# A change to a kernel

A Trainium2 kernel in raw Bass. Each change is traced through the code before it is run; then its result is given, and at the end why.

## The kernel

This version passes the check below. Parts that the changes do not touch are left out, as marked.

~~~python
from contextlib import ExitStack
import numpy as np
import concourse.bass as bass
from concourse import mybir
F32 = mybir.dt.float32
BF16 = mybir.dt.bfloat16
F32R = mybir.dt.float32r
I32 = mybir.dt.int32
U32 = mybir.dt.uint32
U8 = mybir.dt.uint8
ALU = mybir.AluOpType
ACT = mybir.ActivationFunctionType
AX = mybir.AxisListType
P = 128
B, S, D = 16, 256, 256
NCTX, DC = 120, 192
LANES = S // P
TILES = B * LANES
DK = D // P
# ... lines 20 to 31 left out
        self.sem, self.base = sem, 0
    def count(self, n):
        return self.base + n + 1
class Chain:
    def __init__(self, eng, sem):
        self.eng, self.sem, self.n = eng, sem, 0
# ... lines 38 to 44 left out
    def link(self, instruction):
        self.n += 1
        instruction.then_inc(self.sem, 1)
        self.eng.wait_ge(self.sem, self.n)
# ... lines 49 to 52 left out
        held, held_for_one = ctx.enter_context(ExitStack()), ctx.enter_context(ExitStack())
        held_long = ctx.enter_context(ExitStack())
        for lifetime, stage in stages:
# ... lines 56 to 70 left out
class Whole:
    def __init__(self, nc, io, out, ctx):
        self.nc, self.io, self.out = nc, io, out
        self.x_res = ctx.enter_context(nc.sbuf_tensor("x_res", [P, TILES + 1, D], F32))
        self.ident = ctx.enter_context(nc.sbuf_tensor("ident", [P, P], F32))
# ... lines 76 to 84 left out
        self.held = {}
        self.ctx = ctx
        self.chains = {e: ctx.enter_context(nc.semaphore(f"{e}_chain")) for e in ("dve", "pool", "act")}
    def counter(self, name):
        if name not in self.counters:
            self.counters[name] = Counter(self.ctx.enter_context(self.nc.semaphore(name)))
        return self.counters[name]
    def lane(self, s):
        return self.psum[:, 4 * s:4 * s + 4, :]
# ... lines 94 to 103 left out
        w.counter(name).base = HEAD_START
# ... lines 105 to 111 left out
            sp.dma_start(w.ident[:, :], w.io["ident"]).then_inc(first_loaded.sem, 16)
# ... lines 113 to 122 left out
def layernorm_rstd(pool, w, chain, u, s):
    pool.wait_ge(w.counter("stats_ready").sem, w.counter("stats_ready").count(u))
    chain.link(pool.tensor_tensor(w.rstd[:, s:s + 1], w.mean_var[:, s, 1:2], w.eps[:, 0:1], ALU.add))
    pool.tensor_tensor(w.rstd[:, s:s + 1], w.rstd[:, s:s + 1], w.neg_half[:, 0:1],
                       ALU.pow).then_inc(w.counter("rstd_ready").sem, 1)
# ... lines 128 to 133 left out
        last = pe.transpose(bank[:, k * P:(k + 1) * P], xn[:, k * P:(k + 1) * P], ident)
# ... lines 135 to 137 left out
STATE_AT = {name: n for n, name in enumerate(STATE_PARTS)}
HALF_D = D // 2
SPARE = 4 * B * NCTX
def place_states(nc, w, ctx):
    w.held["states"] = ctx.enter_context(nc.sbuf_tensor("ssm_states", [P, len(STATE_PARTS), HALF_D], F32))
def place_powers(nc, w, ctx):
    w.held["powers"] = ctx.enter_context(nc.sbuf_tensor("powers", [P, DK, TILES * P], F32))
    w.held["spare"] = ctx.enter_context(nc.sbuf_tensor("spare", [P, SPARE], F32))
def state(w, name, upto=None):
    first = STATE_AT[name]
# ... lines 148 to 151 left out
    states, io = w.held["states"], w.io
    dt_loaded, loaded = w.counter("dt_loaded"), w.counter("states_loaded")
# ... lines 154 to 157 left out
    for part in ("a_re", "a_im", "c_re", "c_im"):
# ... lines 159 to 174 left out
    link = chain.link
    loaded, dt_ready = w.counter("states_loaded"), w.counter("dt_ready")
# ... lines 177 to 184 left out
    turn = state(w, "sin")
# ... lines 186 to 195 left out
    link = chain.link
# ... lines 197 to 206 left out
    link = chain.link
# ... lines 208 to 244 left out
def power_table(w, far):
    first = TILES * P // 2 if far else 0
# ... lines 247 to 249 left out
    link = chain.link
# ... lines 251 to 280 left out
def attention_and_int8_stage(nc, w, ctx):
# ... lines 282 to 287 left out
    io = w.io
    def sb(name, shape, dt=F32):
        return ctx.enter_context(nc.sbuf_tensor(f"{tag}_{name}", shape, dt))
# ... lines 291 to 299 left out
    is_low = sb("is_low", [2, 1])
    ones_r = sb("ones_r", [P, P], F32R)
# ... lines 302 to 332 left out
    sig = w.counter
# ... lines 334 to 336 left out
        sig(n) for n in ("ctx_copied", "k_psum", "k_ready", "v_psum", "v_ready"))
# ... lines 338 to 340 left out
    normalised, rows_split = sig("normalised"), sig("rows_split")
# ... lines 342 to 364 left out
    with nc.allow_non_contiguous_dma(reason="rows of a weight for each part"), nc.Block() as block:
# ... lines 366 to 419 left out
        def _(dve):
# ... lines 421 to 423 left out
            def prepare_weight8():
# ... lines 425 to 436 left out
                dve.engine_nop().then_inc(w8_quantised.sem, 1)
# ... lines 438 to 441 left out
            def split_bias_row():
# ... lines 443 to 449 left out
                dve.engine_nop().then_inc(rows_split.sem, 1)
            def turn(t, s, batch, exists):
# ... lines 452 to 463 left out
                if exists(3):
                    dve.wait_ge(scores_psum.sem, scores_psum.count(t + 3))
                    chain.link(dve.tensor_reduce(top[:, :, :], scores, AX.X, ALU.max))
                    dve.tensor_tensor(prob[:, p, :, :, :], scores,
                                      top[:, :, :].unsqueeze(3).to_broadcast(all_keys),
                                      ALU.subtract).then_inc(shifted.sem, 1)
# ... lines 470 to 483 left out
                if exists(3):
# ... lines 485 to 487 left out
                    dve.tensor_tensor(prob[:, p, :, :, :], prob[:, p, :, :, :],
                                      total[:, :, :].unsqueeze(3).to_broadcast(all_keys),
                                      ALU.mult).then_inc(normalised.sem, 1)
                if exists(5):
                    layernorm_apply(dve, w, xn[:, p, :], t + 5, p).then_inc(xn_ready.sem, 1)
                if exists(2):
# ... lines 494 to 496 left out
                    dve.engine_nop().then_inc(x_updated.sem, 1)
# ... lines 498 to 514 left out
        def _(act):
# ... lines 516 to 518 left out
            def turn(t, s, batch, exists):
# ... lines 520 to 552 left out
                if s == 0 and exists(4):
                    act.wait_ge(k_psum.sem, k_psum.count(batch + 2))
# ... lines 555 to 557 left out
                if s == 1 and exists(3):
                    act.wait_ge(v_psum.sem, v_psum.count(batch + 2))
# ... lines 560 to 564 left out
        def _(pe):
# ... lines 566 to 576 left out
            def turn(t, s, batch, exists):
                if exists(3):
                    if s == 1:
                        pe.wait_ge(k_ready.sem, k_ready.count(batch + 2))
# ... lines 581 to 589 left out
                if exists(2):
                    pe.wait_ge(normalised.sem, normalised.count(t + 2))
# ... lines 592 to 598 left out
                if exists(4):
                    pe.wait_ge(xn_ready.sem, xn_ready.count(t + 4))
                    transpose_tile(pe, w, xn[:, s, :], w.psum[:, xn_t_bank, :],
                                   w.ident[:, :]).then_inc(xn_t_psum.sem, 1)
                if exists(0):
                    pe.wait_ge(scaled_ready.sem, scaled_ready.count(t))
                if s == 0 and exists(4):
                    pe.wait_ge(ctx_copied.sem, ctx_copied.count(batch + 2))
# ... lines 607 to 617 left out
                if exists(2):
                    if s == 0:
                        pe.wait_ge(v_ready.sem, v_ready.count(batch + 1))
# ... lines 621 to 667 left out
    rest_loaded.base = 64
# ... lines 669 to 674 left out
def narrow_heads_stage(tag, q_w, k_w, v_w, o_w, o_b, q_b, k_b, v_b):
# ... lines 676 to 680 left out
    pair = rows // dim
    cols = parts * pair
    scale = float(dim) ** -0.5
    def place(nc, w, ctx):
        def sb(name, shape, dt=F32):
            return ctx.enter_context(nc.sbuf_tensor(f"{tag}_{name}", shape, dt))
# ... lines 687 to 694 left out
        w.held[tag] = (wq, wk, wv, wo, rows_2, ctx_t, bq, bk, 16 * 9)
    def issue(sp, w):
        io = w.io
        wq, wk, wv, wo, rows_2, ctx_t, bq, bk, _ = w.held[tag]
        loaded = w.counter(f"{tag}_weights_loaded")
# ... lines 700 to 703 left out
        sp.dma_start(rows_2[:, 0, :], io[o_b].partition_broadcast(2)).then_inc(loaded.sem, 16)
        sp.dma_start(rows_2[:, 1, :], io[v_b].partition_broadcast(2)).then_inc(loaded.sem, 16)
# ... lines 706 to 709 left out
    def stage(nc, w, ctx):
        def sb(name, shape, dt=F32):
            return ctx.enter_context(nc.sbuf_tensor(f"{tag}_{name}", shape, dt))
        wq, wk, wv, wo, rows_2, ctx_t, bq, bk, all_loaded = w.held[tag]
        loaded = w.counter(f"{tag}_weights_loaded")
        rows_high = sb("rows_high", [2, 2, D], F32R)
        row_parts = sb("row_parts", [P, 2, D], F32R)
        is_low = sb("is_low", [2, 1])
        ones_r = sb("ones_r", [P, P], F32R)
# ... lines 719 to 732 left out
        prob = sb("prob", [P, LANES, parts, groups, pair, NCTX])
# ... lines 734 to 736 left out
        sig = w.counter
# ... lines 738 to 747 left out
        out_psum, x_updated = sig("out_psum"), sig("x_updated")
        scores = w.psum[:, 0:groups, 0:cols * NCTX].rearrange("p r (k j) -> p r k j", j=NCTX)
        prob_t_banks = (4, 5, 6, 4)
        q_cols = w.psum[:, 4, 0:inner]
# ... lines 752 to 762 stand in the diff
            for t in range(TILES - 4, TILES):
                turn(t, t % LANES, t // LANES, some(t))
        with nc.Block() as block:
            @block.sync
# ... lines 767 to 769 left out
            def _(pool):
# ... lines 771 to 773 left out
                def turn(t, s, batch, exists):
                    if s == 0:
                        chain.restart_always()
                    if s == 1 and exists(3):
                        if exists(1):
                            pool.wait_ge(v_psum.sem, v_psum.count(batch + 1))
# ... lines 780 to 785 stand in the diff
            def _(dve):
                chain = Chain(dve, w.chains["dve"])
                dve.wait_ge(loaded.sem, all_loaded)
                dve.tensor_scalar(is_low[:, :], w.ident[0:2, 1:2], -1.0, None, ALU.mult)
                dve.memset(row_parts[:, :, :].bitcast(F32), 0.0)
                dve.memset(top[:, :, :], 0.0)
                dve.tensor_copy(ones_r[:, :], w.ones[:, :])
                chain.link(dve.tensor_copy(rows_high[:, :, :], rows_2[:, :, :]))
                dve.scalar_tensor_tensor(row_parts[0:2, :, :], rows_high[:, :, :].bitcast(F32), is_low[:, :],
                                         rows_2[:, :, :], ALU.mult, ALU.add)
                dve.tensor_reduce(mask[:, :], w.ident[:, :].rearrange("p (r a e) -> p a r e", a=pair, e=dim),
                                  AX.XY, ALU.max)
                chain.link(dve.tensor_reduce(is_col[:, :], w.ident[:, :].rearrange("p (r k) -> p k r", k=rows)
                                             [:, 0:cols, :], AX.X, ALU.max))
                dve.tensor_tensor(bk_masked[:, :, :], bk[:, :].unsqueeze(2).to_broadcast([P, parts, pair]),
                                  mask[:, :].unsqueeze(1).to_broadcast([P, parts, pair]), ALU.mult)
# ... lines 802 to 804 left out
                dve.engine_nop().then_inc(tables_ready.sem, 1)
                def turn(t, s, batch, exists):
# ... lines 807 to 831 left out
                turns(dve, turn)
                chain.restart_always()
            @block.scalar
            def _(act):
                act.wait_ge(tables_ready.sem, tables_ready.count(0))
                act.wait_ge(v_cleared.sem, v_cleared.count(0))
                def keep_prob_t(u, r):
# ... lines 839 to 844 stand in the diff
                            keep_prob_t(t + 1, r)
                    if exists(2):
                        act.wait_ge(top_t_psum.sem, top_t_psum.count(t + 2))
                        act.activation(top_t[:, :], top_t_cols, ACT.Copy).then_inc(top_t_ready.sem, 1)
# ... lines 849 to 859 left out
                    if s == 1 and exists(3):
                        act.wait_ge(k_psum.sem, k_psum.count(batch + 2))
                        for m in range(parts):
                            for a in range(pair):
                                last = act.activation(k_t[:, m, a, :], kv_cols[:, m * NCTX:(m + 1) * NCTX],
# ... lines 865 to 870 stand in the diff
                            last = act.activation(q_t[:, m, :], q_cols[:, m * P:(m + 1) * P], ACT.Identity,
                                                  bias=bq[:, m:m + 1])
                        last.then_inc(q_ready.sem, 1)
# ... lines 874 to 877 left out
                    if s == 0 and exists(2):
                        act.wait_ge(v_psum.sem, v_psum.count(batch + 1))
                        for a in range(pair):
                            last = act.activation(
                                v[:, a, :].rearrange("j (g a e) -> j g a e", a=pair, e=dim)[:, :, a, :],
# ... lines 883 to 889 stand in the diff
                pe.wait_ge(tables_ready.sem, tables_ready.count(0))
                def turn(t, s, batch, exists):
                    if exists(2):
                        if s == 0:
                            pe.wait_ge(k_ready.sem, k_ready.count(batch + 1))
# ... lines 895 to 897 left out
                        for m in range(parts):
                            for r in range(groups):
                                here = slice(r * rows, (r + 1) * rows)
                                last = pe.matmul(w.psum[:, r, m * pair * NCTX:(m + 1) * pair * NCTX],
                                                 q_t[here, m, :], k_t[here, m, :, :], start=True, stop=True)
                        last.then_inc(scores_psum.sem, 1)
                    if exists(1):
                        pe.wait_ge(exped.sem, exped.count(t + 1))
                        if s == 1:
                            pe.wait_ge(v_ready.sem, v_ready.count(batch + 1))
# ... lines 908 to 916 left out
                    if s == 1 and exists(3):
                        pe.wait_ge(ctx_copied.sem, ctx_copied.count(batch + 2))
# ... lines 919 to 933 left out
                    if exists(2):
# ... lines 935 to 937 left out
                        pe.transpose(top_t_cols, top[:, :, :], w.ident[:, :]).then_inc(top_t_psum.sem, 1)
                    if exists(3):
                        pe.wait_ge(xn_ready.sem, xn_ready.count(t + 3))
                        transpose_tile(pe, w, xn[:, 1 - s, :], xn_t_cols, w.ident[:, :]).then_inc(xn_t_psum.sem, 1)
# ... lines 942 to 970 left out
                    if exists(1):
                        pe.wait_ge(prob_t_ready.sem, prob_t_ready.count((t + 1) * groups + 3))
                        for m in range(parts):
                            for a in range(pair):
                                for r in range(groups):
                                    here = slice(r * rows, (r + 1) * rows)
                                    first = m * P + r * rows
                                    last = pe.matmul(attn_cols[here, m * P:(m + 1) * P], v[:, a, first:first + rows],
                                                     prob_t[:, r, m * pair + a, :], start=(a == 0),
                                                     stop=(a == pair - 1))
                        pe.wait_ge(share_ready.sem, share_ready.count(t + 1))
                        for m in range(parts):
                            last = pe.transpose(share_cols[:, m * P:(m + 1) * P],
                                                share[:, m * heads // parts:(m + 1) * heads // parts, :], w.ident[:, :])
                        last.then_inc(share_psum.sem, 1)
                turns(pe, turn)
# ... lines 987 to 992 left out
    return place, issue, stage
EXPERTS = 16
PAIRS = EXPERTS // 2
CUTS = 4
# ... lines 997 to 1002 stand in the diff
        for k in range(DK):
# ... lines 1004 to 1023 stand in the diff
    xn_low = sb("xn_low", [P, LANES, DK, P], F32R)
    top = sb("top", [P, LANES])
    e = sb("e", [P, LANES, EXPERTS])
    total = sb("total", [P, LANES])
    best = sb("best", [P, LANES, 8])
    best_at = sb("best_at", [P, LANES, 8], U32)
    at = sb("at", [P, LANES, 2])
    pick = sb("pick", [P, LANES, 2, EXPERTS])
    weight = sb("weight", [P, LANES, EXPERTS])
    RING = 3
# ... lines 1034 to 1042 stand in the diff
    gate_psum, shifted, exped = sig("scores_psum"), sig("shifted"), sig("exped")
    weights_ready = sig("inverse_ready")
    expert_psum, gated_ready, gated_used = sig("expert_psum"), sig("gated_ready"), sig("gated_used")
    STATS_AT, NORM_AT, TURN_AT, GATE_AT, SHIFT_AT, EXP_AT, PICK_AT = 0, 0, 2, 3, 3, 4, 4
# ... lines 1047 to 1067 stand in the diff
                    prepare(i * LANES + s + 1, 1 - s)
            chain.restart_always()
# ... lines 1070 to 1076 stand in the diff
                chain.link(dve.tensor_reduce(top[:, s:s + 1], logits, AX.X, ALU.max))
                dve.tensor_scalar(e[:, s, :], logits, top[:, s:s + 1], None, ALU.subtract
                                  ).then_inc(shifted.sem, 1)
            def pick_two(u, s):
# ... lines 1081 to 1086 left out
                for n in range(2):
                    chain.link(dve.tensor_scalar(pick[:, s, n, :], iota[:, :], at[:, s, n:n + 1],
# ... lines 1089 to 1092 left out
            def add_pair(u, s, p):
                n = u * PAIRS + p
                if p > 0:
                    dve.wait_ge(gated_used.sem, gated_used.count(n - 1))
                dve.wait_ge(gated_ready.sem, gated_ready.count(n))
                slot = (s * PAIRS + p) % RING
                chain.link(dve.tensor_tensor(w.x_res[:, u, :], w.x_res[:, u, :], gated[:, slot, 0, :], ALU.add))
# ... lines 1100 to 1120 stand in the diff
                for s in range(LANES):
                    u = i * LANES + s
                    for p in range(PAIRS):
                        add_pair(u, s, p)
# ... lines 1125 to 1134 left out
        def _(act):
            def turned(u, s):
                act.wait_ge(xn_t_psum.sem, xn_t_psum.count(u))
                turned_xn = w.lane(s)[:, 0, 0:D].rearrange("p (k t) -> p k t", t=P)
                act.activation(xn_t[:, s, :, :], turned_xn, ACT.Copy)
                act.activation(xn_high[:, s, :, :], turned_xn, ACT.Copy).then_inc(xn_t_ready.sem, 1)
# ... lines 1141 to 1143 left out
            def gate_pair(u, s, p):
                n = u * PAIRS + p
                local = s * PAIRS + p
                act.wait_ge(expert_psum.sem, expert_psum.count(n))
                back = RING if local >= RING else local % RING + 1
                act.wait_ge(gated_used.sem, gated_used.count(n - back))
                for h in range(2):
                    x = 2 * p + h
                    last = act.activation(gated[:, local % RING, h, :],
                                          w.lane(s)[:, 1 + p % 3, h * D:(h + 1) * D], ACT.Relu,
# ... lines 1154 to 1163 stand in the diff
                    u = i * LANES + s
                    act.wait_ge(weights_ready.sem, weights_ready.count(u))
                    for p in range(PAIRS):
                        gate_pair(u, s, p)
                        if p == TURN_AT:
# ... lines 1169 to 1172 left out
        def _(pe):
            def normalised(u, s):
                pe.wait_ge(xn_ready.sem, xn_ready.count(u))
                transpose_tile(pe, w, xn[:, s, :], w.lane(s)[:, 0, :], w.ident[:, :]).then_inc(xn_t_psum.sem, 1)
            def logits(u, s):
                pe.wait_ge(xn_t_ready.sem, xn_t_ready.count(u))
                for k in range(DK):
# ... lines 1180 to 1217 stand in the diff
    chunk = 4 * NCTX
    chunks = B // 4
    KEYS = B * NCTX
    KT = KEYS // P
# ... lines 1222 to 1228 left out
    io = w.io
    def sb(name, shape, dt=F32):
        return ctx.enter_context(nc.sbuf_tensor(f"global_{name}", shape, dt))
# ... lines 1232 to 1251 left out
    sig = w.counter
    loaded, bout_loaded = sig("weights_loaded"), sig("bout_loaded")
# ... lines 1254 to 1258 left out
    scores_psum, bias_ready, exped = sig("scores_psum"), sig("shifted"), sig("exped")
    prob_t_psum, high_ready, low_ready = sig("prob_t_psum"), sig("prob_t_high_ready"), sig("prob_t_low_ready")
# ... lines 1261 to 1274 left out
    def looked_back(eng, event, n):
        if n >= 0:
            eng.wait_ge(event.sem, event.count(n))
    with nc.Block() as block:
        @block.sync
        def _(sp):
# ... lines 1281 to 1287 left out
            sp.dma_start(bout[:, :], io["L2_xattn_bout"].partition_broadcast(P)).then_inc(bout_loaded.sem, 16)
# ... lines 1289 to 1303 left out
        def _(dve):
# ... lines 1305 to 1317 left out
            for i in range(B):
                if i + 2 < B:
                    measure(i + 2)
                if i in KEYS_BEHIND:
# ... lines 1322 to 1324 left out
                    dve.tensor_tensor(k_low[:, keys], w.psum[:, c, 0:chunk], k_high[:, keys].bitcast(F32),
                                      ALU.subtract).then_inc(k_ready.sem, 1)
                if i == QUERIES_BEHIND:
                    looked_back(dve, q_high_ready, 0)
                    dve.tensor_tensor(q_low[:, 0, :], w.psum[:, 7, :], q_high[:, 0, :].bitcast(F32),
                                      ALU.subtract).then_inc(q_ready.sem, 1)
# ... lines 1331 to 1357 left out
        def _(pe):
            for i in range(B):
# ... lines 1360 to 1367 left out
                if i in KEYS_BEHIND:
                    c = KEYS_BEHIND[i]
                    if c == 0:
                        pe.wait_ge(loaded.sem, loaded.base + 16)
                        pe.wait_ge(kv_loaded.sem, kv_loaded.base + 32)
# ... lines 1373 to 1376 left out
                if i == QUERIES_BEHIND:
                    pe.wait_ge(wq_loaded.sem, wq_loaded.base + 16)
# ... lines 1379 to 1389 left out
    with nc.Block() as block:
        @block.sync
        def _(sp):
            for h in range(heads):
                part = slice(h * dim, (h + 1) * dim)
# ... lines 1395 to 1403 left out
                sp.dma_start(wo[:, :], io["L2_xattn_Wout"][part, :]).then_inc(wo_loaded.sem, 16)
# ... lines 1405 to 1424 left out
        def _(dve):
            chain = Chain(dve, w.chains["dve"])
            def low(dst, psum, high, high_is_ready, n, ready):
                dve.wait_ge(high_is_ready.sem, high_is_ready.count(n))
                dve.tensor_tensor(dst, psum, high.bitcast(F32), ALU.subtract).then_inc(ready.sem, 1)
            def maximum(n, j):
# ... lines 1431 to 1435 left out
                dve.tensor_scalar(bias[:, j % 2:j % 2 + 1], bias[:, j % 2:j % 2 + 1], -scale, None,
                                  ALU.mult).then_inc(bias_ready.sem, 1)
# ... lines 1438 to 1449 left out
            def sums(n, t):
                dve.wait_ge(exped.sem, exped.count((n * QT + QT) * chunks - 1))
                chain.link(dve.tensor_reduce(inverse[:, t % 2, :], part_sum[:, t % 2, :, :], AX.X, ALU.add))
                chain.link(dve.reciprocal(inverse[:, t % 2, :], inverse[:, t % 2, :]))
# ... lines 1454 to 1461 left out
            def head(h, first, last):
                chain.restart_always()
                for t in range(QUADS):
                    n = h * QUADS + t
                    before, after = not (first and t == 0), not (last and t == LAST)
                    turns_head = t == LAST and after
                    for j in range(QT):
                        if turns_head and j == 0:
                            for c in range(chunks):
# ... lines 1471 to 1480 stand in the diff
                            if k == 2 and before:
                                if first and t == 1:
                                    dve.wait_ge(bias_added.sem, bias_added.count(0))
# ... lines 1484 to 1503 left out
        def _(act):
# ... lines 1505 to 1518 left out
            def exponential(n, par, j, c):
                if c == 0:
                    act.wait_ge(bias_ready.sem, bias_ready.count(n * QT + j))
# ... lines 1522 to 1561 left out
        def _(pe):
            pe.wait_ge(loaded.sem, loaded.base + 16)
# ... lines 1564 to 1568 left out
            def keys(h, c, free):
                if c == 0:
                    pe.wait_ge(kv_loaded.sem, kv_loaded.base + 32 * h + 32)
# ... lines 1572 to 1588 left out
            def scores(n, par, j, new_keys=None, fresh=False):
# ... lines 1590 to 1592 left out
                for c in range(chunks):
# ... lines 1594 to 1597 left out
                    part = slice(c * chunk, (c + 1) * chunk)
                    three_passes(w.psum[:, c, 0:chunk], (q_high[:, par, tokens], q_low[:, par, tokens]),
                                 (k_high[:, part], k_low[:, part])).then_inc(scores_psum.sem, 1)
# ... lines 1601 to 1615 left out
            def head(h, first, last):
                for t in range(QUADS):
# ... lines 1618 to 1620 left out
                    for j in range(QT):
# ... lines 1622 to 1636 left out
                        if j == 2 and not (last and t >= LAST - 1):
# ... lines 1638 to 1643 left out
                            if t == LAST - 1:
                                pe.wait_ge(wq_loaded.sem, wq_loaded.base + 16 * h + 32)
                            queries(n + 2, (t + 2) % QUADS)
                        for k in shares[j]:
                            if t == 0 and k % 4 == 0:
                                pe.wait_ge(v_ready.sem, v_ready.count(h * QT + k // 4))
                            pe.wait_ge(low_ready.sem, low_ready.count(n * KT + k))
# ... lines 1651 to 1672 left out
                    if t == 0:
                        pe.wait_ge(wo_loaded.sem, wo_loaded.base + 16 * h + 16)
# ... lines 1675 to 1695 left out
SPARE_AT = {"transform": (0, 2560), "weight": (2560, 3072), "bias": (3072, 3328), "tables": (3328, 7424)}
def spare(w, name):
    first, end = SPARE_AT[name]
    return w.held["spare"][:, first:end]
def issue_ternary(sp, w):
    loaded, transform_loaded = w.counter("ternary_loaded"), w.counter("transform_loaded")
    sp.dma_start(spare(w, "weight").bitcast(I32).rearrange("p (k n) -> p k n", k=DK),
                 w.io["ternary_t"].rearrange("(k p) n -> p k n", p=P)).then_inc(loaded.sem, 16)
    sp.dma_start(spare(w, "bias"), w.io["L2_ffn_bias"].partition_broadcast(P)).then_inc(loaded.sem, 16)
    sp.dma_start(spare(w, "transform")[0:B_PARTS * SEQ_A].rearrange("p (b n) -> p b n", b=B_STEPS),
                 w.io["lag_transform"]).then_inc(transform_loaded.sem, 16)
def ternary_and_spectrum_stage(nc, w, ctx):
    io = w.io
    def sb(name, shape, dt=F32):
        return ctx.enter_context(nc.sbuf_tensor(f"ternary_{name}", shape, dt))
# ... lines 1711 to 1727 left out
    sig = w.counter
    scale_loaded, loaded, transform_loaded = sig("act_scale_loaded"), sig("ternary_loaded"), sig("transform_loaded")
# ... lines 1730 to 1741 left out
    with nc.allow_non_contiguous_dma(reason="biases by partition"), nc.Block() as block:
        @block.sync
        def _(sp):
            sp.dma_start(act_scale[:, :], io["act_scale"].partition_broadcast(P)).then_inc(scale_loaded.sem, 16)
# ... lines 1746 to 1852 left out
        def _(pe):
# ... lines 1854 to 1871 left out
            for t in range(FIRST, B):
# ... lines 1873 to 1882 left out
                if 0 <= t + 2 < B:
# ... lines 1884 to 1887 left out
                    bank = w.psum[:, turned_bank[p], 0:D].bitcast(BF16)
# ... lines 1889 to 1913 left out
def place_selective(nc, w, ctx):
    def keep(name, shape, dt=F32):
        return ctx.enter_context(nc.sbuf_tensor(f"sel_{name}", shape, dt))
# ... lines 1917 to 1928 left out
    held, io = w.held["selective"], w.io
    loaded, late = w.counter("selective_loaded"), w.counter("late_weights_loaded")
# ... lines 1931 to 1937 left out
    sp.dma_start(held["gate"][:, :], io["mod_gate"].partition_broadcast(P)).then_inc(loaded.sem, 16)
# ... lines 1939 to 1948 left out
def selective_stage(nc, w, ctx):
# ... lines 1950 to 1953 left out
    held = w.held["selective"]
    wq, wk, wv, bias_rows, rows = (held[n] for n in ("wq", "wk", "wv", "bias_rows", "rows"))
    gate, w1, b1, w2, forward, backward = (held[n] for n in ("gate", "w1", "b1", "w2", "forward", "backward"))
    text_u8, vision_u8, ctx_t, g_ffn, b_ffn = (held[n] for n in ("text_u8", "vision_u8", "ctx_t", "g_ffn", "b_ffn"))
    def sb(name, shape, dt=F32):
        return ctx.enter_context(nc.sbuf_tensor(f"sel_{name}", shape, dt))
    powers = w.held["powers"]
    room = [[powers[:, k, :], 0] for k in range(2)] + [[w.held["spare"][:, :], 0]]
    def reused(n, shape):
        size = int(np.prod(shape[1:]))
        whole, first = room[n]
# ... lines 1965 to 1971 left out
    is_low = sb("is_low", [2, 1])
    ones_r = sb("ones_r", [P, P], F32R)
# ... lines 1974 to 2007 left out
    sig = w.counter
    loaded, late_loaded = sig("selective_loaded"), sig("late_weights_loaded")
# ... lines 2010 to 2033 left out
        _, mean_var, r, offset = norms[half]
# ... lines 2035 to 2040 left out
        _, mean_var, r, _ = norms["a"]
# ... lines 2042 to 2048 left out
    with nc.Block() as block:
# ... lines 2050 to 2335 left out
        def _(pe):
# ... lines 2337 to 2369 left out
            def iteration(M, T, F, now, done):
# ... lines 2371 to 2426 left out
                if T:
                    i, p = T
                    need(pe, "q_ready", i)
                    for odd in range(2):
                        if odd:
                            need(pe, "scores_half", i)
                        for s in range(LANES):
                            for hd in (odd, 2 + odd):
                                part = slice(hd * dim, (hd + 1) * dim)
# ... lines 2436 to 2496 left out
    film_loaded.base = all_film_loaded
def chosen_attention_stage(nc, w, ctx):
    experts, slots, hp, rotate = 8, 32, 128, 64
# ... lines 2500 to 2502 left out
    io = w.io
    N = B * slots
    def sb(name, shape, dt=F32):
        return ctx.enter_context(nc.sbuf_tensor(f"cho_{name}", shape, dt))
# ... lines 2507 to 2516 left out
    iota = sb("iota", [P, slots])
# ... lines 2518 to 2541 left out
    sig = w.counter
# ... lines 2543 to 2560 left out
    with nc.Block() as block:
# ... lines 2562 to 2566 left out
            sp.dma_start(iota[:, :], io["iota"][1:1 + slots].partition_broadcast(P)).then_inc(of_tables.sem, 16)
# ... lines 2568 to 2602 left out
        def _(dve):
# ... lines 2604 to 2615 left out
            def choose():
# ... lines 2617 to 2619 left out
                dve.engine_nop().then_inc(sig(stepped).sem, 1)
# ... lines 2621 to 2625 left out
                dve.engine_nop().then_inc(sig(stepped).sem, 1)
                need(dve, turned, 1)
                link(dve.tensor_copy(chosen_t[:, :, :], w.psum[:, 1, 0:S].rearrange("p (l x) -> p l x", l=LANES)))
                dve.engine_nop().then_inc(sig(stepped).sem, 1)
# ... lines 2630 to 2641 left out
            def turn_heads(e):
                base = 3 * (e % 2)
# ... lines 2644 to 2652 left out
                dve.engine_nop().then_inc(sig("qkv_kept").sem, 1)
            def shift_scores(i):
# ... lines 2655 to 2659 left out
                dve.tensor_tensor(masked[:, :, :], masked[:, :, :], top[:, :].unsqueeze(2).to_broadcast(in_group),
                                  ALU.subtract).then_inc(sig("shifted").sem, 1)
            def weight_hot(i):
                need(dve, "hot_t_psum", i - 1)
                link(one_hot(i, hot))
                dve.tensor_tensor(hot, hot, score_t[:, :, of_batch(i)].unsqueeze(3).to_broadcast(places),
                                  ALU.mult).then_inc(sig("gated_ready").sem, 1)
            def normalise(i):
                need(dve, "exped", i)
                link(dve.reciprocal(total[:, :], total[:, :]))
                dve.tensor_tensor(masked[:, :, :], masked[:, :, :], total[:, :].unsqueeze(2).to_broadcast([P, GROUPS, P]),
                                  ALU.mult).then_inc(sig("normalised").sem, 1)
# ... lines 2672 to 2676 left out
            for i in range(B):
                measure(i)
                if i == 0:
                    link(dve.memset(wr_wide[:, :, :], 0.0))
                    dve.wait_ge(of_gate.sem, 16)
                    dve.tensor_copy(wr_wide[:, :, P - experts:P], wr[:, :, :]).then_inc(sig("tables_ready").sem, 1)
            dve.wait_ge(of_tables.sem, of_tables.base + 16 * 5)
# ... lines 2684 to 2709 left out
        def _(act):
# ... lines 2711 to 2745 left out
            for e in range(experts):
                base = 3 * (e % 2)
# ... lines 2748 to 2773 left out
        def _(pe):
            def gate(i):
                need(pe, "xn_t_ready", i)
                first = P - experts - i * experts
# ... lines 2778 to 2817 left out
            pe.wait_ge(of_tables.sem, of_tables.base + 16 * 5)
# ... lines 2819 to 2833 left out
            pe.wait_ge(of_weights.sem, of_weights.base + 16 * 3)
# ... lines 2835 to 2837 left out
            for e in range(experts):
                base = 3 * (e % 2)
# ... lines 2840 to 2849 left out
            for i in range(B):
# ... lines 2851 to 2874 left out
                for g, _ in groups:
                    for x in range(HALF):
                        rows = slice(x * slots, (x + 1) * slots)
# ... lines 2878 to 2882 left out
    w.advance(**{name: experts for name in per_expert})
    w.advance(**{name: 1 for name in single})
    w.advance(half_swapped=2 * experts, choice_step=3, choice_turned=3)
place_narrow_heads, issue_narrow_heads, narrow_heads = narrow_heads_stage(
    "self1", "L1_xattn_w_q", "L1_xattn_w_k", "L1_xattn_w_v", "L1_xattn_w_o", "L1_xattn_b_o", "L1_xattn_b_q",
    "L1_xattn_b_k", "L1_xattn_b_v")
# ... lines 2889 to 2897 stand in the diff
    ("hold long", place_selective),
    ("compute", ternary_and_spectrum_stage),
    ("last of long", selective_stage),
    ("compute", chosen_attention_stage),
]
def shape_tables():
    turn = 2.0 * np.pi / FREQ
# ... lines 2905 to 2908 left out
    last = np.cos(np.pi * t)
# ... lines 2910 to 2953 left out
    for part in ("A_re", "A_im", "C_re", "C_im"):
# ... lines 2955 to 2963 left out
    arrays, io = {}, {}
    for name, a in lay_out(inputs).items():
        arrays[f"in_{name}"] = a
        io[name] = nc.dram_tensor(f"in_{name}", a.shape, mybir.dt.from_np(a.dtype), kind="ExternalInput").ap()
# ... lines 2968 to 2971 left out
~~~

## The check

Each version is built for the chip and then run in the instruction-level simulator with its race detector on. The run must end, and the outputs must be finite and agree with the reference within bounds. A version can fail by a data race, a semaphore race, a deadlock, NaN or inf, wrong values, a read of memory that it has not written, or a refusal by the build. The simulator fills memory that was never written with NaN and refuses most reads of bytes that still belong to an earlier tile. The race detector takes semaphore waits and drains, with what follows from them, as order. Queue order serves between TensorE's matmuls and transposes, except in the row-tile case below; on another engine it does not order a compute instruction's write after an earlier compute instruction's read, whatever the distance. It also counts as data races, when nothing orders them, two engines on one PSUM bank and 32-partition quadrant, reads included; two matmuls from different row tiles of one tiling mode into one bank and quadrant; and two Pool instructions in which different Q7 cores both read or both write the same 16 partitions, the cores being counted from each operand's start partition. A wait on an engine's compute instruction covers its earlier compute instructions. Most reads of SBUF or PSUM bytes last written under another tensor's name are refused, padding included.

## Change 1, to the kernel above

~~~diff
--- before.py
+++ after.py
@@ -752,11 +752,13 @@
         xn_t_cols, kv_cols = w.psum[:, 5, 0:D], w.psum[:, 5, D:2 * D]
         top_t_cols, out_cols = w.psum[:, 6, 0:P], w.psum[:, 6, D:2 * D]
         attn_cols, share_cols = w.psum[:, 7, 0:inner], w.psum[:, 7, inner:2 * inner]
-        def turns(eng, turn):
+        def turns(eng, turn, between=None):
             def some(t):
                 return lambda ahead: 0 <= t + ahead < TILES
             for t in range(-4, 0):
                 turn(t, t % LANES, t // LANES, some(t))
+            if between is not None:
+                between()
             with eng.Fori(0, B - 2) as i:
                 for s in range(LANES):
                     turn(i * LANES + s, s, i, lambda ahead: True)
@@ -780,6 +782,8 @@
                         pool.tensor_copy(ctx_b[:, :, :], ctx_t[:, :, batch + 2, :]).then_inc(ctx_copied.sem, 1)
                     if exists(4):
                         layernorm_rstd(pool, w, chain, t + 4, s)
+                    if s == 0 and exists(0):
+                        low_of_expert(pool, w, batch)
                 turns(pool, turn)
                 chain.restart_always()
             @block.vector
@@ -839,6 +843,9 @@
                     act.wait_ge(prob_t_psum.sem, prob_t_psum.count(u * groups + r))
                     act.activation(prob_t[:, r, :, :], w.psum[0:NCTX, prob_t_banks[r], 0:cols * P]
                                    .rearrange("p (k t) -> p k t", t=P), ACT.Copy).then_inc(prob_t_ready.sem, 1)
+                def weights_of_experts():
+                    for c in range(CUTS):
+                        act.wait_ge(w.counter(f"cut{c}_loaded").sem, 16 * DK)
                 def turn(t, s, batch, exists):
                     if exists(1):
                         for r in range(3):
@@ -865,6 +872,8 @@
                                                       ACT.Identity, bias=bk_masked[:, m, a:a + 1],
                                                       scale=mask[:, a:a + 1])
                         last.then_inc(k_ready.sem, 1)
+                    if s == 0 and exists(0):
+                        high_of_expert(act, w, batch)
                     if exists(3):
                         act.wait_ge(q_psum.sem, q_psum.count(t + 3))
                         for m in range(parts):
@@ -883,7 +892,7 @@
                                 kv_cols[0:NCTX, :].rearrange("j (g a e) -> j g a e", a=pair, e=dim)[:, :, a, :],
                                 ACT.Copy)
                         last.then_inc(v_ready.sem, 1)
-                turns(act, turn)
+                turns(act, turn, weights_of_experts)
             @block.tensor
             def _(pe):
                 pe.wait_ge(loaded.sem, all_loaded)
@@ -997,6 +1006,11 @@
 EC = EXPERTS // CUTS
 def place_experts(nc, w, ctx):
     w.held["experts"] = ctx.enter_context(nc.sbuf_tensor("moe_we", [P, DK, EXPERTS, D], F32))
+def place_expert_parts(nc, w, ctx):
+    def sb(name, shape, dt=F32):
+        return ctx.enter_context(nc.sbuf_tensor(f"moe_{name}", shape, dt))
+    w.held["expert_parts"] = (sb("we_high", [P, DK, EXPERTS, D], F32R), sb("we_low", [P, DK, EXPERTS, D], F32R))
+    w.held["expert_gate"] = (sb("gate", [P, DK, EXPERTS]), sb("iota", [P, EXPERTS]))
 def issue_experts(sp, w):
     we = w.held["experts"]
     for c in range(CUTS):
@@ -1004,20 +1018,30 @@
             sp.dma_start(we[:, k, c * EC:(c + 1) * EC, :],
                          w.io["expert_t"][k * P:(k + 1) * P, c * EC:(c + 1) * EC, :]
                          ).then_inc(w.counter(f"cut{c}_loaded").sem, 16)
+    gate, iota = w.held["expert_gate"]
+    gate_loaded = w.counter("expert_gate_loaded")
+    sp.dma_start(gate[:, :, :], w.io["gate_t"].rearrange("(k p) e -> p k e", p=P)).then_inc(gate_loaded.sem, 16)
+    sp.dma_start(iota[:, :], w.io["iota"][0:EXPERTS].partition_broadcast(P)).then_inc(gate_loaded.sem, 16)
+def high_of_expert(act, w, e):
+    we, (we_high, _) = w.held["experts"], w.held["expert_parts"]
+    act.activation(we_high[:, :, e, :], we[:, :, e, :], ACT.Copy).then_inc(w.counter("we_high_ready").sem, 1)
+def low_of_expert(pool, w, e):
+    we, (we_high, we_low) = w.held["experts"], w.held["expert_parts"]
+    high_ready = w.counter("we_high_ready")
+    pool.wait_ge(high_ready.sem, high_ready.count(e))
+    pool.tensor_tensor(we_low[:, :, e, :], we[:, :, e, :], we_high[:, :, e, :].bitcast(F32), ALU.subtract
+                       ).then_inc(w.counter("we_low_ready").sem, 1)
 def experts_stage(nc, w, ctx):
     io = w.io
     def sb(name, shape, dt=F32):
         return ctx.enter_context(nc.sbuf_tensor(f"moe_{name}", shape, dt))
-    gate = sb("gate", [P, DK, EXPERTS])
-    we = w.held["experts"]
-    we_high = sb("we_high", [P, DK, EXPERTS, D], F32R)
-    we_low = sb("we_low", [P, DK, EXPERTS, D], F32R)
-    be = sb("be", [2, EXPERTS, D])
-    be_high = sb("be_high", [2, EXPERTS, D], F32R)
+    gate, iota = w.held["expert_gate"]
+    we_high, we_low = w.held["expert_parts"]
+    be = sb("be", [2, 2, EC, D])
+    be_high = sb("be_high", [2, EC, D], F32R)
     be_parts = sb("be_parts", [P, EXPERTS, D], F32R)
     ones_r = sb("ones_r", [P, P], F32R)
     is_low = sb("is_low", [2, 1])
-    iota = sb("iota", [P, EXPERTS])
     xn = sb("xn", [P, LANES, D])
     xn_t = sb("xn_t", [P, LANES, DK, P])
     xn_high = sb("xn_high", [P, LANES, DK, P], F32R)
@@ -1034,9 +1058,8 @@
     gated = sb("gated", [P, RING, 2, D])
     sig = w.counter
     loaded = sig("weights_loaded")
-    few_loaded = loaded.base + 16 * 4
-    cut_loaded = [sig(f"cut{c}_loaded") for c in range(CUTS)]
-    high_ready, low_ready = sig("we_high_ready"), sig("we_low_ready")
+    rows_loaded = [loaded.base + 16 * 2 * (c + 1) for c in range(CUTS)]
+    gate_loaded, low_ready = sig("expert_gate_loaded"), sig("we_low_ready")
     bias_ready, bias_cleared = sig("expert_bias_ready"), sig("expert_bias_cleared")
     xn_ready, xn_t_psum, xn_t_ready = sig("xn_ready"), sig("xn_t_psum"), sig("xn_t_ready")
     parts_ready = sig("xn_parts_ready")
@@ -1047,21 +1070,29 @@
     with nc.Block() as block:
         @block.sync
         def _(sp):
-            sp.dma_start(gate[:, :, :], io["gate_t"].rearrange("(k p) e -> p k e", p=P)).then_inc(loaded.sem, 16)
-            sp.dma_start(iota[:, :], io["iota"][0:EXPERTS].partition_broadcast(P)).then_inc(loaded.sem, 16)
-            for row in range(2):
-                sp.dma_start(be[row:row + 1, :, :], io["L1_ffn_expert_b"].rearrange("(a e) n -> a e n", a=1)
-                             ).then_inc(loaded.sem, 16)
+            for c in range(CUTS):
+                if c >= 2:
+                    sp.wait_ge(bias_ready.sem, bias_ready.count(c - 2))
+                for row in range(2):
+                    sp.dma_start(be[row:row + 1, c % 2, :, :], io["L1_ffn_expert_b"][c * EC:(c + 1) * EC, :]
+                                 .rearrange("(a e) n -> a e n", a=1)).then_inc(loaded.sem, 16)
         @block.gpsimd
         def _(pool):
             chain = Chain(pool, w.chains["pool"])
-            def prepare(u, s):
-                layernorm_rstd(pool, w, chain, u, s)
+            def low_part(u, s):
                 pool.wait_ge(xn_t_ready.sem, xn_t_ready.count(u))
                 pool.tensor_tensor(xn_low[:, s, :, :], xn_t[:, s, :, :], xn_high[:, s, :, :].bitcast(F32),
                                    ALU.subtract).then_inc(parts_ready.sem, 1)
-            pool.memset(be_parts[:, :, :].bitcast(F32), 0.0).then_inc(bias_cleared.sem, 1)
-            prepare(0, 0)
+            def prepare(u, s):
+                layernorm_rstd(pool, w, chain, u, s)
+                low_part(u, s)
+            def clear_rows(c):
+                pool.memset(be_parts[:, c * EC:(c + 1) * EC, :].bitcast(F32), 0.0).then_inc(bias_cleared.sem, 1)
+            layernorm_rstd(pool, w, chain, 0, 0)
+            clear_rows(0)
+            low_part(0, 0)
+            for c in range(1, CUTS):
+                clear_rows(c)
             with pool.Fori(0, B) as i:
                 chain.restart_always()
                 for s in range(LANES):
@@ -1070,7 +1101,6 @@
         @block.vector
         def _(dve):
             chain = Chain(dve, w.chains["dve"])
-            dve.wait_ge(loaded.sem, few_loaded)
             def shift(u, s):
                 logits = w.lane(s)[:, 0, 0:EXPERTS]
                 dve.wait_ge(gate_psum.sem, gate_psum.count(u))
@@ -1100,21 +1130,24 @@
                 dve.tensor_tensor(w.x_res[:, u, :], w.x_res[:, u, :], gated[:, slot, 1, :],
                                   ALU.add).then_inc(gated_used.sem, 1)
             layernorm_stats(dve, w, chain, 0, 0)
-            dve.tensor_scalar(is_low[:, :], w.ident[0:2, 1:2], -1.0, None, ALU.mult)
+            def split_rows(c):
+                part = slice(c * EC, (c + 1) * EC)
+                dve.wait_ge(loaded.sem, rows_loaded[c])
+                chain.link(dve.tensor_copy(be_high[:, :, :], be[:, c % 2, :, :]))
+                dve.wait_ge(bias_cleared.sem, bias_cleared.count(c))
+                chain.link(dve.scalar_tensor_tensor(be_parts[0:2, part, :], be_high[:, :, :].bitcast(F32),
+                                                    is_low[:, :], be[:, c % 2, :, :], ALU.mult, ALU.add))
+                dve.engine_nop().then_inc(bias_ready.sem, 1)
+            chain.link(dve.tensor_scalar(is_low[:, :], w.ident[0:2, 1:2], -1.0, None, ALU.mult))
             dve.tensor_copy(ones_r[:, :], w.ones[:, :])
-            chain.link(dve.tensor_copy(be_high[:, :, :], be[:, :, :]))
-            dve.wait_ge(bias_cleared.sem, bias_cleared.count(0))
-            chain.link(dve.scalar_tensor_tensor(be_parts[0:2, :, :], be_high[:, :, :].bitcast(F32), is_low[:, :],
-                                                be[:, :, :], ALU.mult, ALU.add))
-            dve.engine_nop().then_inc(bias_ready.sem, 1)
             layernorm_apply(dve, w, xn[:, 0, :], 0, 0).then_inc(xn_ready.sem, 1)
+            split_rows(0)
             shift(0, 0)
-            for c in range(CUTS):
-                dve.wait_ge(high_ready.sem, high_ready.count(c))
-                part = (slice(None), slice(None), slice(c * EC, (c + 1) * EC), slice(None))
-                dve.tensor_tensor(we_low[part], we[part], we_high[part].bitcast(F32), ALU.subtract
-                                  ).then_inc(low_ready.sem, 1)
+            split_rows(1)
+            dve.wait_ge(gate_loaded.sem, 16 * 2)
             pick_two(0, 0)
+            for c in range(2, CUTS):
+                split_rows(c)
             chain.restart_always()
             with dve.Fori(0, B) as i:
                 chain.restart_always()
@@ -1154,10 +1187,6 @@
                                           scale=weight[:, s, x:x + 1])
                 last.then_inc(gated_ready.sem, 1)
             turned(0, 0)
-            for c in range(CUTS):
-                act.wait_ge(cut_loaded[c].sem, 16 * DK)
-                part = (slice(None), slice(None), slice(c * EC, (c + 1) * EC), slice(None))
-                act.activation(we_high[part], we[part], ACT.Copy).then_inc(high_ready.sem, 1)
             exponential(0, 0)
             with act.Fori(0, B) as i:
                 for s in range(LANES):
@@ -1180,38 +1209,41 @@
                     last = pe.matmul(w.lane(s)[:, 0, 0:EXPERTS], xn_t[:, s, k, :], gate[:, k, :],
                                      start=(k == 0), stop=(k == DK - 1))
                 last.then_inc(gate_psum.sem, 1)
+            def tile(u, s, first=False):
+                pe.wait_ge(parts_ready.sem, parts_ready.count(u))
+                for p in range(PAIRS):
+                    bank = w.lane(s)[:, 1 + p % 3, :]
+                    if p >= 3:
+                        pe.wait_ge(gated_ready.sem, gated_ready.count(u * PAIRS + p - 3))
+                    if first and p % 2 == 0:
+                        pe.wait_ge(bias_ready.sem, bias_ready.count(p // 2))
+                    pe.matmul(bank, ones_r[:, :], be_parts[:, 2 * p:2 * p + 2, :], start=True, stop=False)
+                    for k in range(DK):
+                        pair = (slice(None), k, slice(2 * p, 2 * p + 2), slice(None))
+                        pe.matmul(bank, xn_low[:, s, k, :], we_high[pair], start=False, stop=False)
+                        pe.matmul(bank, xn_high[:, s, k, :], we_low[pair], start=False, stop=False)
+                        last = pe.matmul(bank, xn_high[:, s, k, :], we_high[pair], start=False,
+                                         stop=(k == DK - 1))
+                    last.then_inc(expert_psum.sem, 1)
+                    if p == TURN_AT:
+                        normalised(u + 1, 1 - s)
+                    if p == GATE_AT:
+                        logits(u + 1, 1 - s)
             normalised(0, 0)
-            pe.wait_ge(loaded.sem, few_loaded)
+            pe.wait_ge(gate_loaded.sem, 16 * 2)
             logits(0, 0)
-            pe.wait_ge(bias_ready.sem, bias_ready.count(0))
-            pe.wait_ge(high_ready.sem, high_ready.count(CUTS - 1))
-            pe.wait_ge(low_ready.sem, low_ready.count(CUTS - 1))
-            with pe.Fori(0, B) as i:
+            pe.wait_ge(low_ready.sem, low_ready.count(EXPERTS - 1))
+            for s in range(LANES):
+                tile(s, s, first=(s == 0))
+            with pe.Fori(1, B) as i:
                 for s in range(LANES):
-                    u = i * LANES + s
-                    pe.wait_ge(parts_ready.sem, parts_ready.count(u))
-                    for p in range(PAIRS):
-                        bank = w.lane(s)[:, 1 + p % 3, :]
-                        if p >= 3:
-                            pe.wait_ge(gated_ready.sem, gated_ready.count(u * PAIRS + p - 3))
-                        pe.matmul(bank, ones_r[:, :], be_parts[:, 2 * p:2 * p + 2, :], start=True, stop=False)
-                        for k in range(DK):
-                            pair = (slice(None), k, slice(2 * p, 2 * p + 2), slice(None))
-                            pe.matmul(bank, xn_low[:, s, k, :], we_high[pair], start=False, stop=False)
-                            pe.matmul(bank, xn_high[:, s, k, :], we_low[pair], start=False, stop=False)
-                            last = pe.matmul(bank, xn_high[:, s, k, :], we_high[pair], start=False,
-                                             stop=(k == DK - 1))
-                        last.then_inc(expert_psum.sem, 1)
-                        if p == TURN_AT:
-                            normalised(u + 1, 1 - s)
-                        if p == GATE_AT:
-                            logits(u + 1, 1 - s)
-    loaded.base = few_loaded
+                    tile(i * LANES + s, s)
+    loaded.base = rows_loaded[CUTS - 1]
     w.advance(**{name: TILES + 1 for name in (
         "stats_ready", "rstd_ready", "xn_ready", "xn_t_psum", "xn_t_ready", "xn_parts_ready", "scores_psum",
         "shifted", "exped", "inverse_ready")})
     w.advance(expert_psum=TILES * PAIRS, gated_ready=TILES * PAIRS, gated_used=TILES * PAIRS,
-              we_high_ready=CUTS, we_low_ready=CUTS, expert_bias_ready=1, expert_bias_cleared=1)
+              we_high_ready=EXPERTS, we_low_ready=EXPERTS, expert_bias_ready=CUTS, expert_bias_cleared=CUTS)
 def global_attention_stage(nc, w, ctx):
     heads, dim = 8, 128
     scale = 1.5 * float(dim) ** -0.5
@@ -1471,10 +1503,10 @@
                                 low_keys(h + 1, c)
                         elif after:
                             maximum(n + 1, j)
+                        if j == 0:
+                            sums(n, t)
                         if j == 1 and before:
                             output(n - 1, (t - 1) % QUADS, 1)
-                        if j == 2:
-                            sums(n, t)
                         if j == 2 and not (last and t >= LAST - 1):
                             low_queries(n + 2, t % 2)
                         for k in turned_in[j]:
@@ -2889,9 +2921,10 @@
 STAGES = [
     ("hold long", place_states),
     ("hold", place_experts),
-    ("hold for one stage", place_narrow_heads),
+    ("hold", place_narrow_heads),
     ("compute", attention_and_int8_stage),
-    ("last of one stage", narrow_heads),
+    ("hold", place_expert_parts),
+    ("compute", narrow_heads),
     ("last of all", experts_stage),
     ("hold long", place_powers),
     ("compute", global_attention_stage),
~~~

### Trace

**Step 1. Hunks in order.**
- `turns` gains `between`, called after the prologue trips.
- Narrow-heads Pool turn: `low_of_expert(pool, w, batch)` at `s == 0 and exists(0)`.
- Narrow-heads ScalarE: `weights_of_experts` waits on the four `cut{c}_loaded`; `high_of_expert` is called per batch.
- `place_expert_parts` holds `we_high`, `we_low`, `gate`, `iota`. `issue_experts` also loads `gate` and `iota` on `expert_gate_loaded`.
- `experts_stage`: `be` becomes `[2, 2, EC, D]` and `be_high` `[2, EC, D]`, with four thresholds `rows_loaded` on one semaphore.
- Sync queue: eight row DMAs, two per cut, gated on `bias_ready` from c = 2.
- Pool: `be_parts` is cleared in four pieces. VectorE: `split_rows(c)` four times.
- ScalarE loses the cut loop. PE peels batch 0 as `tile(...)`, then `Fori(1, B)`.
- `advance` numbers change. In global attention `sums(n, t)` moves from j == 2 to j == 0. `STAGES` gains `place_expert_parts`, and the lifetimes of `place_narrow_heads` and `narrow_heads` change.

**Step 2. Does the split cover all sixteen experts?** The prologue t = -4..-1 has `exists(0)` false. `Fori(0, B - 2)` gives batches 0 to 13, and t = 28 and 30 give batches 14 and 15 at s = 0. That is 16 calls, e = 0..15, one increment each on `we_high_ready` and `we_low_ready`, matching `we_high_ready=EXPERTS, we_low_ready=EXPERTS`. In trip e Pool waits `high_ready.count(e)`, and ScalarE increments after writing `we_high[:, :, e, :]`. The operands are SBUF only, so Pool is legal there. ScalarE waits all four cuts at `16 * DK` = 32, the total of two DMAs on each semaphore, before the first `we` read. Pool's own read of `we` follows through `we_high_ready`. Closed.

**Step 3. Placement.** `issue_experts` now needs `w.held["expert_gate"]`, which `place_expert_parts` supplies after `attention_and_int8_stage`. The call to `issue_experts` is not printed. The sync body of the narrow stage has room for one line there, and that would fit. No verdict rests on it.

**Step 4. Space.** `be` falls from 16384 to 8192 bytes per partition and `be_high` from 16384 to 4096, a saving of 20480. The narrow-heads weights now stay held during the experts stage, and their shapes are left out, as is the number of state parts. The total cannot be formed.

**Step 5. Gate and iota.** Both DMAs add to `expert_gate_loaded`. PE waits 32 before `logits(0, 0)`, and VectorE waits 32 before `pick_two(0, 0)`. These are full totals, so no partial threshold arises here. The removed `few_loaded` wait on VectorE covered `iota`; the new one stands before its first printed reader. Closed.

**Step 6. The bias rows.** The writer lines are
`for c in range(CUTS):`
`if c >= 2: sp.wait_ge(bias_ready.sem, bias_ready.count(c - 2))`
`for row in range(2): sp.dma_start(be[row:row + 1, c % 2, :, :], ...).then_inc(loaded.sem, 16)`.
With base L, the queue issues:
- c = 0: row 0 and row 1, 32 in total.
- c = 1: row 0 and row 1, 32 more, with no wait before them.
- c = 2 after `bias_ready` reaches its first count, c = 3 after its second.

The thresholds are L+32, L+64, L+96 and L+128. `split_rows(0)` executes `dve.wait_ge(loaded.sem, rows_loaded[0])`, that is L+32, then reads `be[:, 0, :, :]`.

Can something other than the two c = 0 DMAs raise the semaphore to L+32? Four DMAs, worth 64, may be in flight at that moment. c = 0 row 0 and c = 1 row 0 finishing first give L+32 while row 1 of slot 0 is still unwritten. The Trainium skill's DMA page says that completion is not FIFO per issuing engine, that two DMAs through one engine are not ordered, and that two DMAs in flight sharing one semaphore let a wait for the earlier one pass early. Nothing between c = 0 and c = 1 on the sync queue waits, and `bias_ready` gates only c >= 2. The single semaphore therefore has a wait that different increments can meet.

**Step 7. The later cuts.** c = 2 is issued after `bias_ready.count(0)`, which shows only that `split_rows(0)` ended. The c = 1 DMAs may still be open, so L+64 in `split_rows(1)` can be met by c = 2 increments as well. At L+96, c = 3 waits for `bias_ready.count(1)`, itself granted after the weak wait. Only L+128 is a full total. The contrast is `cut{c}_loaded`, with one semaphore per cut.

**Step 8. Reuse of `be` and `be_high`.** `split_rows(0)` links the copy and the subtraction before `engine_nop().then_inc(bias_ready.sem, 1)`, so the c = 2 DMA into slot 0 comes after the slot's readers. `be_high` is rewritten only after its linked reader. `is_low` is now linked before use. These reuse orders hold; the arrival order of step 6 does not.

**Step 9. Clears and the peeled PE tile.** Pool clears cut 0 before `low_part(0, 0)`, which waits for `xn_t_ready`. VectorE issues `layernorm_apply` before `split_rows(0)`, so that chain advances and no cycle forms. `split_rows(1)` needs `clear_rows(1)`, reached after `low_part(0, 0)`, whose inputs do not depend on `shift`. PE in `tile(0, 0, first=True)` waits `bias_ready.count(p // 2)` at p = 0, 2, 4, 6, giving cuts 0 to 3, and `2 * p` lies in cut p // 2 since EC = 4. At p = 3 it needs `gated_ready.count(0)`, which follows `pick_two(0, 0)`, placed before `split_rows(2)`. `low_ready.count(15)` covers both weight parts, Pool having waited for ScalarE. The loop from 1 to 15 plus the peel gives 32 tiles. No deadlock is visible here.

**Step 10. `sums` moved.** It waits for the exponentials of quad n, `(n * QT + QT) * chunks - 1`, now before `output(n - 1, ...)` at j == 1. It writes `inverse[:, t % 2]`, while the previous output belongs to the other parity. The ScalarE and PE order that would decide an added stall is left out; nothing printed shows a cycle.

**Step 11. Weighing.** The partial waits on `loaded` at L+32 and L+64 are present in the program order itself, whatever the timing, because four unordered DMAs feed the first one. The unordered read of `be` is a consequence of the same fault, but the ambiguous wait comes before that read. Space and the unseen issue call remain open and are less supported. The forecast is a semaphore race on the bias rows' load semaphore.

Verdict before the run: it fails with a semaphore race (chance of passing: 10 in 100).

### Result

The version failed with a semaphore race.

~~~text
SemaphoreRace: DVE (I-2626) waits for semaphore $173 weights_loaded >= 32, which can be met by SP (I-2566) (incremented it to 16), SP (I-2567) (incremented it to 32) and also by SP (I-2568) (incremented it to 48), SP (I-2569) (incremented it to 64): on hardware the wait may pass after either.
~~~

## Trying a fix

Step 6 found this, and step 7 its repeat: the DVE wait at 32 is `split_rows(0)`; I-2566 and I-2567 are cut 0's rows, I-2568 and I-2569 cut 1's. Each cut's increments must follow the previous cut's, which a wait on the sync queue supplies without another semaphore.

~~~diff
--- before.py
+++ after.py
@@ -1072,4 +1072,6 @@
         def _(sp):
             for c in range(CUTS):
+                if c >= 1:
+                    sp.wait_ge(loaded.sem, rows_loaded[c - 1])
                 if c >= 2:
                     sp.wait_ge(bias_ready.sem, bias_ready.count(c - 2))
~~~

Before cut c is issued, every increment for earlier cuts has arrived, so 32, 64 and 96 become full totals, and the sync queue's own waits are exact too. Cut 1 still loads before `split_rows(0)` ends, so both slots stay in use. No count or space changes, and the new wait depends only on DMAs already issued, so it closes no cycle. What remains is a hidden fault in the moved `sums` or in the space total, neither fully printed. Chance of passing: 77 in 100.

The patched version passed the check.

The run confirms that the added wait removes the race and that no other fault showed in the simulator; the patched version was not run on a chip. The patch cures the fault but gives up the overlap of one cut's loads with the next's. "must follow" is too strong: a semaphore per cut would also do. "still loads before" is too: cut 1 can, but nothing orders it. No other place needs mending.

## Why change 1 failed

A wait on a shared semaphore shows that the DMAs it counts have landed only when every other increment is ordered after the wait or after the counted increments. The Trainium skill's DMA page says that two DMAs in flight on one semaphore can meet such a count early, and the message reports that case: cut 1's increments were ordered after neither. Before the change `few_loaded`, base plus `16 * 4`, was that full sum for the stage's four loads. A chip could be harmed: the page reports stale reads on trn2 in such a case.

The trace in hindsight. Step 6 decided it, with the right pair of cuts and the same semaphore; the message shows its base to be 0. Step 3 left the unseen issue call open, step 4 the space total, and step 10 the order around the moved `sums`. The repair leaves those places alone and passes, so the build and the simulator accept them. The partial waits at L+64 and L+96 in step 7 were not reported, as the message names only one wait; in the patched version each is a full total of what has been issued before the next cut.

To carry over. When one load is cut into pieces that share a semaphore, list for each wait every DMA that can add to the semaphore beyond those the threshold counts. Each of them must be ordered after the wait or after the counted increments; otherwise the threshold does not show that its own piece has landed.
